# A change to a kernel

A Trainium2 kernel in raw Bass. Each change is traced through the code before it is run; then its result is given, and at the end why.

## The inputs

The reference program's inputs, by name, type and shape:

~~~text
L0_attn_a_x: float32 [8, 512, 128]
L0_attn_a_Wq: float32 [128, 128]
L0_attn_a_bq: float32 [128]
L0_attn_a_Wk: float32 [128, 128]
L0_attn_a_bk: float32 [128]
L0_attn_a_Wv: float32 [128, 128]
L0_attn_a_bv: float32 [128]
L0_attn_a_Wo: float32 [128, 128]
L0_attn_a_bo: float32 [128]
L0_attn_a_alpha: float32 [16, 5]
L0_attn_a_phi: float32 [16, 5]
L0_attn_a_temperature: float32 [1]
L0_attn_a_gamma: float32 [128]
L0_attn_a_beta: float32 [128]
L0_attn_b_Wq: float32 [128, 128]
L0_attn_b_bq: float32 [128]
L0_attn_b_Wk: float32 [128, 128]
L0_attn_b_bk: float32 [128]
L0_attn_b_Wv: float32 [128, 128]
L0_attn_b_bv: float32 [128]
L0_attn_b_dist_emb: float32 [511, 8]
L0_ffn_W_router: float32 [128, 8]
L0_ffn_W_up: float32 [8, 128, 512]
L0_ffn_W_down: float32 [8, 512, 128]
L0_ffn_W_sh_up: float32 [128, 512]
L0_ffn_W_sh_down: float32 [512, 128]
~~~

## The kernel

This version passes the check below. Parts that the changes do not touch are left out, as marked.

~~~python
from contextlib import ExitStack
import numpy as np
import concourse.bass as bass
from concourse import mybir
F32 = mybir.dt.float32
BF16 = mybir.dt.bfloat16
I32 = mybir.dt.int32
U32 = mybir.dt.uint32
ALU = mybir.AluOpType
ACT = mybir.ActivationFunctionType
AX = mybir.AxisListType
P = 128
B, L, D = 8, 512, 128
H, HD = 16, 8
QT = L // P
NT = B * QT
HG = 4
NG = B * H // HG
GPB = H // HG
# ... lines 20 to 36 left out
ROWS = ODD + NR
# ... lines 38 to 41 left out
def build(nc, a):
    ctx = ExitStack()
    with ctx:
        dram = {
            n: nc.dram_tensor(n, (B * H, NR, L), BF16, kind="Internal").ap()
            for n in ("qa_parts", "ka_parts", "qb_parts", "kb_parts")
        }
        dram["xn"] = nc.dram_tensor("xn", (NT * P, D), F32, kind="Internal").ap()
        dram["ys"] = nc.dram_tensor("ys", (TILES * P, D), F32, kind="Internal").ap()
        dram["t_parts"] = nc.dram_tensor("t_parts", (NR, 2, WIN), BF16, kind="Internal").ap()
        dram["v_b"] = nc.dram_tensor("v_b", (B, P, GPB * QT * HG * VW), F32, kind="Internal").ap()
        def sb(c, name, shape, dt=F32):
            return c.enter_context(nc.sbuf_tensor(name, shape, dt))
        def ps(c, name, shape, dt=F32):
            return c.enter_context(nc.psum_tensor(name, shape, dt))
        held = []
        def sem(c, name):
            held.append(nc.alloc_semaphore(name=name))
            return held[-1]
# ... lines 61 to 64 left out
        dram["wave_out"] = nc.dram_tensor("wave_out", (NG + 1, P, L), F32, kind="Internal").ap()
# ... lines 66 to 68 left out
        with ExitStack() as c:
# ... lines 70 to 72 left out
            with ExitStack() as c2:
                X = sb(c2, "X", [P, NT, D])
                project_block(nc, sb, ps, sem, "a", a, X, V, ident, mv, rstd, dram, params, bound)
            wave_attention(nc, sb, ps, sem, a, V, ident, dram, params, bound)
        X = sb(ctx, "X2", [P, NT, D])
        wave_output(nc, sb, ps, sem, a, X, ident, mv, rstd, dram)
        layer_norm(nc, sb, sem, "lnf1", X, mv, rstd)
        experts(nc, sb, ps, sem, "f1", a, X, ident, mv, rstd, dram)
        clear_semaphores()
        with ExitStack() as c:
            tables = Tables(c, sb, sem)
            project_block(nc, sb, ps, sem, "b", a, X, None, ident, mv, rstd, dram, None, None, tables)
# ... lines 85 to 104 stand in the diff
        var = sb(c, name + "_var", [P, NT])
        root = sb(c, name + "_root", [P, NT])
        t1 = sb(c, name + "_t1", [P, NT])
        t2 = sb(c, name + "_t2", [P, NT])
        stat = sem(c, name + "_stat")
        aggr = sem(c, name + "_aggr")
        var_ready = sem(c, name + "_var_ready")
        root_ready = sem(c, name + "_root_ready")
        step = sem(c, name + "_step")
        block = c.enter_context(nc.Block())
        @block.vector
        def _(dve):
            for t in range(NT):
                dve.bn_stats(stats[:, t, :], src[:, t, :]).then_inc(stat, 1)
            for t in range(NT):
                dve.wait_ge(stat, t + 1)
                dve.bn_aggr(mv[:, t, :], stats[:, t, :]).then_inc(aggr, 1)
            dve.wait_ge(aggr, NT)
            dve.tensor_scalar(var[:], mv[:, :, 1], 1e-5, None, ALU.add).then_inc(var_ready, 1)
            dve.wait_ge(root_ready, 1)
            dve.reciprocal(t1[:], root[:]).then_inc(step, 1)
            dve.wait_ge(step, 1)
            dve.tensor_tensor(t2[:], t1[:], t1[:], ALU.mult).then_inc(step, 1)
            dve.wait_ge(step, 2)
            dve.scalar_tensor_tensor(out=t2[:], in0=t2[:], scalar=-0.5, in1=var[:],
                                     op0=ALU.mult, op1=ALU.mult).then_inc(step, 1)
            dve.wait_ge(step, 3)
            dve.tensor_scalar(t2[:], t2[:], 1.5, None, ALU.add).then_inc(step, 1)
            dve.wait_ge(step, 4)
            dve.tensor_tensor(rstd[:], t1[:], t2[:], ALU.mult).then_inc(step, 1)
        @block.scalar
        def _(act):
            act.wait_ge(var_ready, 1)
            act.activation(root[:], var[:], ACT.Sqrt).then_inc(root_ready, 1)
def project_block(nc, sb, ps, sem, layer, a, X, V, ident, mv, rstd, dram, params, bound, tables=None):
# ... lines 140 to 142 left out
    NS = len(sides)
    SPLIT = (0, 2 * QT, NT)
    with ExitStack() as c:
# ... lines 146 to 203 left out
        stored = [[sem(c, f"{layer}_stored{s}{u}") for u in range(2)] for s in range(NS)]
# ... lines 205 to 210 left out
        block = c.enter_context(nc.Block())
        nload = 6 + (3 if wave else 0)
        each = 16 * len(PLACES[LEFT])
        @block.sync
        def _(sp):
            x = a["x"].rearrange("b (t p) d -> b p t d", p=P)
            def load_x(b):
                sp.dma_start(X[:, b * QT:(b + 1) * QT, :], x[b]).then_inc(x_loaded[b], 16)
            def send(b):
                u = b % 2
                for s, (_, dst, order) in enumerate(sides):
                    for w, first, step, count in PLACES[order]:
# ... lines 223 to 227 left out
                        ).then_inc(stored[s][u], 16)
# ... lines 229 to 238 left out
            for t, src in ((wq, "wq"), (wk, "wk"), (wv, "wv")):
                sp.dma_start(t[:], a[layer + "_" + src]).then_inc(small, 16)
            for t, src in ((bq, "bq"), (bk, "bk")):
                sp.dma_start(t[:], a[layer + "_" + src]).then_inc(small, 16)
# ... lines 243 to 249 left out
            if not wave:
                sp.wait_ge(tables.zeroed, 1)
# ... lines 252 to 265 left out
            for u in range(2):
                if not wave:
                    sp.wait_ge(v_stored[u], 16 * (B // 2))
                for s in range(NS):
                    sp.wait_ge(stored[s][u], each * (B // 2))
            if wave:
                sp.wait_ge(t_stored, 32 * len(PLACES[LEFT]))
        @block.vector
        def _(dve):
            def statistics(k):
                lo, hi = SPLIT[k], SPLIT[k + 1]
                some = slice(lo, hi)
                for t in range(lo, hi):
                    if wave and t % QT == 0:
                        dve.wait_ge(x_loaded[t // QT], 16)
                    dve.bn_stats(stats[:, t, :], X[:, t, :]).then_inc(stat, 1)
# ... lines 282 to 298 left out
            def normalise(b):
                if b >= 2:
                    dve.wait_ge(xT_ps, b - 1)
                for t in range(b * QT, (b + 1) * QT):
                    dve.tensor_scalar(xn[:, b % 2, t % QT, :], X[:, t, :], mv[:, t, 0:1], rstd[:, t:t + 1],
# ... lines 304 to 314 left out
            def residues(b):
                u = b % 2
                for s in range(NS):
                    dve.wait_ge(high, b * NS + s + 1)
                    if wave:
                        dve.tensor_reduce(top[:, s, b:b + 1], full[s][:, u, :], AX.X, ALU.max,
# ... lines 321 to 323 left out
            def lows(b):
                u = b % 2
                for s in range(NS):
                    dve.wait_ge(mid, b * NS + s + 1)
                    if b >= 2:
                        dve.wait_ge(stored[s][u], each * (b // 2))
# ... lines 330 to 362 left out
            if wave:
                dve.wait_ge(topped, NS * B)
                dve.tensor_reduce(topr[:], top[:], AX.X, ALU.max).then_inc(topped, 1)
# ... lines 366 to 383 left out
        if not wave:
            @block.gpsimd
            def _(pool):
                pool.memset(tables.T[:], 0.0).then_inc(tables.zeroed, 1)
        if wave:
            @block.gpsimd
            def _(pool):
                pool.memset(ident[:], 0.0).then_inc(made, 1)
                pool.memset(t_full[:], 0.0).then_inc(t_clear, 1)
                pool.wait_ge(made, 1)
                pool.affine_select(out=ident[:], in_=ident[:], compare_op=ALU.not_equal, fill=1.0,
                                   base=0, pattern=[[-1, P]], channel_multiplier=1).then_inc(ident_made, 1)
                pool.wait_ge(t_loaded, 32)
                pool.tensor_scalar(t_full[:], t_full[:], SHARP, None, ALU.mult).then_inc(t_step, 1)
                pool.wait_ge(t_step, 1)
                pool.tensor_copy(t_part["h"][:], t_full[:]).then_inc(t_step, 1)
                pool.wait_ge(t_step, 2)
                pool.tensor_tensor(t_rest[:], t_full[:], t_part["h"][:], ALU.subtract).then_inc(t_step, 1)
                pool.wait_ge(t_step, 3)
                pool.tensor_copy(t_part["m"][:], t_rest[:]).then_inc(t_step, 1)
                pool.wait_ge(t_step, 4)
                pool.tensor_tensor(t_rest[:], t_rest[:], t_part["m"][:], ALU.subtract).then_inc(t_step, 1)
                pool.wait_ge(t_step, 5)
                pool.tensor_copy(t_part["l"][:], t_rest[:]).then_inc(t_step, 1)
                pool.wait_ge(topped, NS * B + 1)
                pool.partition_all_reduce(topa[:], topr[:], P, bass.bass_isa.ReduceOp.max).then_inc(topped, 1)
                pool.wait_ge(topped, NS * B + 2)
                pool.tensor_tensor(bound[:], topa[:, 0:1], topa[:, 1:2], ALU.mult).then_inc(topped, 1)
        @block.scalar
        def _(act):
# ... lines 414 to 417 left out
            def take_rows(b):
# ... lines 419 to 421 left out
                act.copy(xnT[:, b % 2, :], psT[:, b % 2, :]).then_inc(xT, 1)
            def take_side(b, s):
# ... lines 424 to 435 left out
                if b >= 2:
                    act.wait_ge(stored[s][u], each * (b // 2))
                act.copy(part[s, "h"][:, u, :], full[s][:, u, :]).then_inc(high, 1)
            def take_rest(b, s):
                act.wait_ge(residue, b * NS + s + 1)
                act.copy(part[s, "m"][:, b % 2, :], rest[s][:, b % 2, :]).then_inc(mid, 1)
# ... lines 442 to 453 left out
        @block.tensor
        def _(pe):
# ... lines 456 to 483 left out
def wave_attention(nc, sb, ps, sem, a, V, ident, dram, params, bound):
# ... lines 485 to 491 left out
    with ExitStack() as c:
# ... lines 493 to 507 left out
        psO = ps(c, "psO", [P, L])
# ... lines 509 to 524 left out
        out_stored = sem(c, "wave_stored")
# ... lines 526 to 529 left out
        block = c.enter_context(nc.Block())
# ... lines 531 to 534 left out
        @block.sync
        def _(sp):
            for u in range(2):
                load(sp, u, u)
            def pair(gg, last):
                for u in range(2):
                    g = gg * 2 + u
                    sp.wait_ge(out_taken, g + 1 + C_TAKEN)
                    sp.dma_start(dram["wave_out"][bass.ds(g, 1), :, :].rearrange("g p n -> p (g n)"),
                                 og[:]).then_inc(out_stored, 16)
                    if not last:
                        sp.wait_ge(s_ps, (g + 1) * 2 * HG + C_SPS)
                        load(sp, g + 2, u)
            with sp.Fori(0, NG // 2 - 1) as gg:
                pair(gg, False)
            pair(NG // 2 - 1, True)
            sp.wait_ge(out_taken, NG + 1 + C_TAKEN)
            sp.dma_start(dram["wave_out"][NG, :, :], og[:]).then_inc(out_stored, 16)
            sp.wait_ge(out_stored, 16 * (NG + 1) + C_STORED)
        @block.gpsimd
        def _(pool):
            pool.tensor_copy(par[:, 0, :, :], params[:, 0, :, :]).then_inc(par_ready, 1)
            with pool.Fori(0, B) as b:
                for gi in range(GPB):
                    g, u = b * GPB + gi, gi % 2
                    pool.wait_ge(out_ps, g - 1 + C_OUT)
                    pool.sem_inc(pool_step, 1)
                    pool.tensor_copy(Vg[:, u, :, :, :], V[:, bass.ds(g, 1), :, :, :]
                                     .rearrange("p a q h d -> p (a q) h d")).then_inc(v_ready, 1)
                    pool.wait_ge(par_ready, g + 1)
                    for h in range(HG):
                        pool.wait_ge(summed, (g * HG + h) * 2 - 2 + C_SUMMED)
                        for f in range(PE_F):
                            ins = pool.tensor_tensor(diag[:, h % 2, f, :], ident[:],
                                                     par[:, u, 1, h * NF + f:h * NF + f + 1]
                                                     .to_broadcast((P, P)), ALU.mult)
                        ins.then_inc(diag_ready, 1)
                        if h == 1:
                            pool.wait_ge(added, g * HG * ADDS + C_ADDED)
                            pool.wait_ge(cut, g * HG * NF + C_CUT)
                            pool.sem_inc(pool_step, 1)
                            pool.tensor_copy(par[:, 1 - u, :, :], params[:, (gi + 1) % GPB, :, :]
                                             ).then_inc(par_ready, 1)
            pool.wait_ge(out_ps, NG - 1 + C_OUT)
            pool.tensor_copy(Vg[:, 0, :, :, :], V[:, NG, :, :, :]).then_inc(v_ready, 1)
        @block.tensor
        def _(pe):
            for credit, n in ((s_ps, C_SPS), (s_ready, C_SREADY), (turned, C_TURNED), (last_turned, C_LAST), (cut, C_CUT), (sine, C_SINE),
                              (used, C_USED), (summed, C_SUMMED), (added, C_ADDED), (diag_ready, C_DIAG),
                              (out_ps, C_OUT), (out_taken, C_TAKEN),
                              (out_stored, C_STORED)):
# ... lines 586 to 593 left out
            def values(g, slot, heads):
# ... lines 595 to 598 left out
                for kt in range(QT):
                    for h in heads:
                        row = h * (P // HG)
                        mm = pe.matmul(psO[row:row + VW, :],
# ... lines 603 to 644 left out
        @block.scalar
        def _(act):
            def take_scores(n, u, h, ng, half, general):
# ... lines 648 to 650 left out
                if general:
                    act.copy(s[:, h % SR, cols], psS[:].rearrange("p a n -> p (a n)")).then_inc(s_ready, 1)
# ... lines 653 to 670 left out
            def outputs(g):
                act.wait_ge(out_ps, g + 1 + C_OUT)
                act.wait_ge(out_stored, g * 16 + C_STORED)
                act.copy(og[:], psO[:]).then_inc(out_taken, 1)
            def pair(gg, last, general):
                for u in range(2):
                    g = gg * 2 + u
                    for h in range(HG):
                        n = g * HG + h
                        final = last and u == 1 and h == HG - 1
                        more = not (last and u == 1 and h >= HG - 2)
                        for f in range(NF):
# ... lines 683 to 685 left out
                            if f == NF - 1 and not final and not general and (h + 1) % HG in ACT_LAST:
# ... lines 687 to 712 left out
        @block.vector
        def _(dve):
# ... lines 715 to 730 left out
            def make_angles(n, u, h, gs, general):
                dve.wait_ge(s_ready, gs + (h + 1) * 2 + C_SREADY)
                per_head = NF - 1 if general else NF - 2
                for f in range(NF + 1):
                    if f < PE_F - 1:
                        dve.wait_ge(used, (n - 2) * (PE_F - 1) + f + 1 + C_USED)
                    elif f == PE_F - 1:
                        dve.wait_ge(summed, (n - 2) * 2 + 2 + C_SUMMED)
                    elif f < NF:
# ... lines 740 to 742 left out
                    if f:
# ... lines 744 to 746 left out
                        elif f < NF:
# ... lines 748 to 766 left out
            def pair(gg, last, general):
                for u in range(2):
                    g = gg * 2 + u
                    for h in range(HG):
                        n = g * HG + h
                        final = last and u == 1 and h == HG - 1
                        nu, nh, ng = (u, h + 1, g) if h < HG - 1 else (1 - u, 0, g + 1)
                        if h == HG - 1 and not final:
                            dve.wait_ge(par_ready, g + 2)
                        if not final:
# ... lines 777 to 784 left out
            dve.memset(psO[:], 0.0).then_inc(cleared, 1)
# ... lines 786 to 795 left out
def wave_output(nc, sb, ps, sem, a, X, ident, mv, rstd, dram):
    with ExitStack() as c:
        Y = sb(c, "Y", [P, NT, D])
        with ExitStack() as c2:
# ... lines 800 to 818 left out
            block = c2.enter_context(nc.Block())
            @block.sync
            def _(sp):
                sp.sem_inc(t_ps, 1)
                sp.sem_inc(y_ready, QT)
                sp.sem_inc(o_ready, 1)
                sp.sem_inc(g_ps, 2)
                sp.dma_start(wo[:], a["wo"]).then_inc(loaded, 16)
                sp.dma_start(bo[:], a["bo"].to_broadcast((P, D))).then_inc(loaded, 16)
                sp.dma_start(X[:], a["x"].rearrange("b (t p) d -> p (b t) d", p=P)).then_inc(loaded, 16)
                with sp.Fori(0, B // 2) as bb:
                    for u in range(2):
                        sp.wait_ge(g_ps, bb * 2 + u + 1)
                        sp.dma_start(o[:, u, :, :], dram["wave_out"][bass.ds((bb * 2 + u) * GPB + 1, GPB), :, :]
                                     .rearrange("g p n -> p g n")).then_inc(o_loaded[u], 16)
                sp.wait_ge(loaded, 48)
            @block.scalar
            def _(act):
                with act.Fori(0, B) as b:
                    act.wait_ge(t_ps, b + 2)
                    act.copy(oT[:], psT[:]).then_inc(t_ready, 1)
            @block.tensor
            def _(pe):
                pe.wait_ge(loaded, 48)
                with pe.Fori(0, B // 2) as bb:
                    for u in range(2):
                        b = bb * 2 + u
                        pe.wait_ge(o_loaded[u], bb * 16 + 16)
                        pe.wait_ge(o_ready, b + 1)
                        for qt in range(QT):
                            for g in range(GPB):
                                mm = pe.transpose(psG[:, qt, g, :, :].rearrange("p h n -> p (h n)"),
                                                  o[:, u, g, qt * P:(qt + 1) * P], ident[:])
                        mm.then_inc(g_ps, 1)
                        pe.wait_ge(o_ready, b + 2)
                        for qt in range(QT):
                            mm = pe.transpose(psT[:, qt * P:(qt + 1) * P], oq[:, qt, :], ident[:])
                        mm.then_inc(t_ps, 1)
                        pe.wait_ge(t_ready, b + 1)
                        pe.wait_ge(y_ready, b * QT + QT)
                        for qt in range(QT):
                            mm = pe.matmul(psY[:, qt, :], oT[:, qt * P:(qt + 1) * P], wo[:], start=True, stop=True)
                        mm.then_inc(y_ps, 1)
            @block.vector
            def _(dve):
                dve.wait_ge(loaded, 48)
                with dve.Fori(0, B) as b:
                    dve.wait_ge(g_ps, b + 3)
                    dve.tensor_scalar(orec[:, 0, :, :], psG[:, :, :, :, HD].rearrange("p q g h -> p q (g h)"),
                                      1e-10, None, ALU.add).then_inc(o_sum, 1)
                    dve.wait_ge(o_sum, b + 1)
                    dve.reciprocal(orec[:, 1, :, :], orec[:, 0, :, :]).then_inc(o_rec, 1)
                    dve.wait_ge(o_rec, b + 1)
                    dve.wait_ge(t_ps, b + 1)
                    dve.tensor_tensor(oq[:].rearrange("p q (h d) -> p q h d", h=H),
                                      psG[:, :, :, :, 0:HD].rearrange("p q g h d -> p q (g h) d"),
                                      orec[:, 1, :, :].rearrange("p q (h o) -> p q h o", o=1)
                                      .to_broadcast((P, QT, H, HD)), ALU.mult).then_inc(o_ready, 1)
                    dve.wait_ge(y_ps, b + 1)
                    for qt in range(QT):
                        dve.tensor_tensor(Y[:, bass.ds(b * QT + qt, 1), :].rearrange("p a n -> p (a n)"),
                                          psY[:, qt, :], bo[:], ALU.add).then_inc(y_ready, 1)
        layer_norm(nc, sb, sem, "lny", Y, mv, rstd)
        with ExitStack() as c2:
# ... lines 883 to 886 left out
            block = c2.enter_context(nc.Block())
            HALF_T = NT // 2
            @block.sync
            def _(sp):
                sp.dma_start(gamma[:], a["gamma"].to_broadcast((P, D))).then_inc(loaded, 16)
                sp.dma_start(beta[:], a["beta"].to_broadcast((P, D))).then_inc(loaded, 16)
                sp.wait_ge(loaded, 32)
            @block.vector
            def _(dve):
                for t in range(NT):
                    dve.tensor_scalar(Y[:, t, :], Y[:, t, :], mv[:, t, 0:1], rstd[:, t:t + 1],
                                      ALU.subtract, ALU.mult).then_inc(step, 1)
                dve.wait_ge(loaded, 32)
                dve.wait_ge(step, NT)
                wide = (P, NT, D)
                dve.tensor_tensor(Y[:], Y[:], gamma[:].rearrange("p (o d) -> p o d", o=1).to_broadcast(wide),
                                  ALU.mult).then_inc(step, 1)
                dve.tensor_tensor(X[:], X[:], beta[:].rearrange("p (o d) -> p o d", o=1).to_broadcast(wide),
                                  ALU.add).then_inc(step, 1)
# ... lines 906 to 911 stand in the diff
    NSCAT = 2 * NT
    RING_Y = 8
    R_BANK, K_BANK = 2, 3
    I_BANK = 2
    U_BANKS = (4, 5, 6)
    S_BANKS = (7, 0, 1)
    TU_BANKS, TY_BANKS = (4, 5, 6), (7, 3)
    xn_d, y_d = dram["xn"], dram["ys"]
    with ExitStack() as c:
# ... lines 921 to 995 left out
        xs_loaded = [sem(c, f"{name}_xs_loaded{i}") for i in range(3)]
        xs_turned = sem(c, name + "_xs_turned")
        xsT_ready = sem(c, name + "_xsT_ready")
        wt_ready = sem(c, name + "_wt_ready")
        up = sem(c, name + "_up")
        h_ready = sem(c, name + "_h_ready")
        hT_ready = sem(c, name + "_hT_ready")
        down = sem(c, name + "_down")
        ys_ready = sem(c, name + "_ys_ready")
# ... lines 1005 to 1010 stand in the diff
            def store(g):
                sp.wait_ge(ys_ready, g + 1)
                sp.dma_start(y_d[g * GT * P:(g + 1) * GT * P, :].rearrange("(t p) d -> p t d", p=P),
                             ys[:, g % 2, :].rearrange("p (t d) -> p t d", d=D)).then_inc(ys_stored[g % 2], 16)
            sp.dma_start(wr[:], a["w_router"]).then_inc(wr_loaded, 16)
            sp.dma_start(su[:], a["w_sh_up"]).then_inc(shared_loaded, 16)
            sp.dma_start(sd[:], a["w_sh_down"]).then_inc(shared_loaded, 16)
            sp.dma_start(wu[:], a["w_up"]).then_inc(experts_loaded, 16)
            sp.dma_start(wd[:], a["w_down"]).then_inc(experts_loaded, 16)
            for b in range(B):
                sp.wait_ge(xn_ready, (b + 1) * QT)
                sp.dma_start(xn_d[b * L:(b + 1) * L, :].rearrange("(t p) d -> p t d", p=P),
# ... lines 1023 to 1028 stand in the diff
        @block.gpsimd
        def _(pool):
            pool.memset(tri[:], 1.0).then_inc(made, 1)
            pool.memset(ones[:], 1.0).then_inc(made, 1)
            pool.memset(scan[:], 0.0).then_inc(made, 1)
            pool.memset(upto[:], 0.0).then_inc(made, 1)
            pool.iota(desc[:], pattern=[[-1, E]], base=E, channel_multiplier=0,
                      allow_small_or_imprecise_dtypes=True).then_inc(made, 1)
            pool.iota(ahead[:], pattern=[[1, TILES]], base=0, channel_multiplier=0,
                      allow_small_or_imprecise_dtypes=True).then_inc(made, 1)
# ... lines 1039 to 1045 left out
            pool.affine_select(out=tri[:], in_=tri[:], compare_op=ALU.is_gt, fill=0.0, base=0,
# ... lines 1047 to 1060 left out
            for n in range(NSCAT):
                t, k = divmod(n, 2)
                if n >= RING_Y:
                    pool.wait_ge(combined, n - RING_Y + 1)
# ... lines 1065 to 1068 left out
        @block.vector
        def _(dve):
# ... lines 1071 to 1075 left out
            for t in range(NT):
                dve.tensor_scalar(xn[:, t, :], X[:, t, :], mv[:, t, 0:1], rstd[:, t:t + 1],
# ... lines 1078 to 1080 left out
            dve.tensor_reduce(top[:, 0, :], prob[:], AX.X, ALU.max).then_inc(step, 1)
# ... lines 1082 to 1086 left out
            dve.tensor_reduce(best[:, 0, :], first[:], AX.X, ALU.max).then_inc(step, 1)
# ... lines 1088 to 1093 left out
            dve.tensor_reduce(top[:, 1, :], rest[:], AX.X, ALU.max).then_inc(step, 1)
# ... lines 1095 to 1099 left out
            dve.tensor_reduce(best[:, 1, :], second[:], AX.X, ALU.max).then_inc(step, 1)
# ... lines 1101 to 1144 left out
            dve.tensor_reduce(slotf[:, 0, :], first[:], AX.X, ALU.add).then_inc(step, 1)
            dve.tensor_reduce(slotf[:, 1, :], second[:], AX.X, ALU.add).then_inc(step, 1)
# ... lines 1147 to 1155 left out
            def add_shared(b):
                dve.wait_ge(s_down, (b + 1) * HT)
                dve.tensor_tensor(X[:, b * QT:(b + 1) * QT, :], X[:, b * QT:(b + 1) * QT, :],
# ... lines 1159 to 1181 left out
            dve.tensor_reduce(owner[:], past[:], AX.X, ALU.add).then_inc(step, 1)
# ... lines 1183 to 1212 left out
            for n in range(NSCAT):
# ... lines 1214 to 1217 left out
                else:
                    dve.wait_ge(combined, n)
                dve.scalar_tensor_tensor(out=X[:, t, :], in0=yg[:, n % RING_Y, :], scalar=wts[:, k, t:t + 1],
                                         in1=X[:, t, :], op0=ALU.mult, op1=ALU.add).then_inc(combined, 1)
        @block.scalar
        def _(act):
            for b in range(B):
                act.wait_ge(t_ps, b + 1)
                act.copy(xnT[:, b, :], pp[:, b % 2, :]).then_inc(t_ready, 1)
            act.wait_ge(logits, 1)
            act.activation(prob[:], psR, ACT.Sigmoid).then_inc(prob_ready, 1)
            for n in range(B * HT):
                act.wait_ge(s_up, n + 1)
                if n >= 2:
                    act.wait_ge(s_hid, n - 1)
                act.activation(relu[:, n % 2, :], pp[:, U_BANKS[n % 3], :], ACT.Relu).then_inc(s_relued, 1)
                act.wait_ge(s_relued, n + 1)
                if n >= 2:
                    act.wait_ge(s_down, n - 1)
                act.activation(hid[:, n % 2, :], relu[:, n % 2, :], ACT.Square).then_inc(s_hid, 1)
            def take_rows(g):
                act.wait_ge(xs_turned, g + 1)
                if g >= 2:
                    act.wait_ge(up, (g - 1) * GT)
                act.copy(xsT[:, g % 2, :], pp[:, g % 2, :]).then_inc(xsT_ready, 1)
            take_rows(0)
            for i in range(TILES):
                if i % GT == 2 and i // GT + 1 < NG_T:
                    take_rows(i // GT + 1)
                act.wait_ge(h_ready, i + 1)
                if i >= 3:
                    act.wait_ge(down, i - 2)
                act.activation(hT[:, i % 3, :], h[:, i % 3, :], ACT.Square).then_inc(hT_ready, 1)
        @block.tensor
        def _(pe):
# ... lines 1253 to 1354 left out
def distance_attention(nc, sb, ps, sem, a, X, ident, dram, tables):
    PAIRS = P // 2
    NB = 2
    BH = NB * H
    NQ = B // NB * QT
    NU = NQ * QT
    CH = 4
    CP = P // CH
# ... lines 1363 to 1367 left out
    KS = QT - 1
    KB = 2
# ... lines 1370 to 1372 left out
    def ks_of(u):
        return (0, 1, 2, 0)[tile_of(u)] if u // (QT * QT) % 2 == 0 else (2, 1, 0, 2)[tile_of(u)]
    def kb_of(u):
        return (tile_of(u) + u // (QT * QT)) % 2
    def chunks(kind, u):
        return [(kind, u, k) for k in range(4)]
    def unit_head(u, q):
        c, r2 = chunks("c", u), chunks("r2", u + 1)
        if q is None:
            return [step for k in range(4) for step in (c[k], r2[k])] + chunks("r1", u + 1)
        r1 = chunks("r1", u + 1)
        return [c[0], ("pv", q, 6), ("o", q, 0), r2[0], c[1], ("pv", q, 7), r1[0], c[2], r1[1], r1[2], c[3], r1[3],
                r2[1], r2[2], r2[3], ("o", q, 1)]
    def unit_mixed(u):
        c, r1, r2 = chunks("c", u), chunks("r1", u + 1), chunks("r2", u + 1)
        return [c[0], r1[0], c[1], r1[1], r1[2], r1[3], c[2], r2[0], c[3], r2[1], r2[2], r2[3]]
    def unit_turned(u, q):
        c = chunks("c", u)
        r1, r2 = (chunks("r1", u + 1), chunks("r2", u + 1)) if q + 1 < NQ else ([], [])
        e = [("e", q, j) for j in range(NPAIR)]
        v = [("pv", q, j) for j in range(NQUAD)]
        return ([c[0]] + r1 + [c[1], e[0], e[1], c[2], e[2], e[3], v[0], e[4], e[5], v[1], c[3], e[6], e[7], v[2]] +
                r2[0:1] + [e[8], e[9], v[3]] + r2[1:2] + [e[10], e[11], v[4]] + r2[2:3] + [e[12], e[13]] + r2[3:4] +
                [v[5], e[14], e[15]])
    plan = chunks("r1", 0) + chunks("r2", 0) + unit_head(0, None)
    for q in range(NQ):
        u = q * QT
        plan += unit_mixed(u + 1) + unit_mixed(u + 2) + unit_turned(u + 3, q)
        plan += unit_head(u + QT, q) if q + 1 < NQ else [("pv", q, 6), ("o", q, 0), ("pv", q, 7), ("o", q, 1)]
    def dve_head(u, q):
        a, x = chunks("add", u), chunks("max", u)
        ctx = [("ctx", q, 0)] if q is not None else []
        return [a[0]] + ctx + [x[0], a[1], x[1], a[2], x[2], a[3], x[3]]
    def dve_mixed(u, ctx):
        a, x = chunks("add", u), chunks("max", u)
        return ctx + [a[0], a[1], x[0], x[1], a[2], a[3], x[2], x[3]]
# ... lines 1409 to 1416 stand in the diff
        dve_plan += dve_mixed(u + 1, [("ctx", q - 1, 1)] if q else []) + dve_mixed(u + 2, []) + dve_turned(u + 3, q)
        dve_plan += dve_head(u + QT, q) if q + 1 < NQ else [("ctx", q, 0), ("ctx", q, 1)]
    fills = [step for step in plan if step[0] != "pv"]
    fill = {step: n for n, step in enumerate(fills)}
    by_act = {step: n + 1 for n, step in enumerate(s for s in fills if s[0] in ("r1", "r2", "e"))}
    taken_by_dve = {"add": "c", "ctx": "o"}
    by_dve = {(taken_by_dve[kind], i, k): n + 1
              for n, (kind, i, k) in enumerate(s for s in dve_plan if s[0] in taken_by_dve)}
    def first_uses(buffer_of):
# ... lines 1426 to 1433 left out
    k_loads, k_spreads = first_uses(ks_of), first_uses(kb_of)
    def k_landed(u):
        return sum(1 for v in k_loads if v <= u and ks_of(v) == ks_of(u))
    def spread_steps():
        for kind, i in (("q", 0), ("k", 0), ("k", 1)):
            yield kind, i
        for q in range(NQ):
            u = q * QT
            yield "k", u + 2
            yield "k", u + 3
            if q + 1 < NQ:
                yield "q", q + 1
# ... lines 1446 to 1452 stand in the diff
        ks = sb(c, "ks", [ROWS, KS, BH, P], BF16)
        qb = sb(c, "qb", [ROWS, PAIRS, 2, BH], BF16)
        kb = sb(c, "kb", [ROWS, KB, PAIRS, 2, BH], BF16)
        r1 = sb(c, "r1", [P, 2, BH, P])
        S = sb(c, "S", [P, BH, L])
        W = sb(c, "W", [P, RING_W, 2, L])
        Vb = sb(c, "Vb", [P, NB, GPB, QT, HG, VW])
        mx = sb(c, "mx", [P, BH, QT])
        m = sb(c, "m", [P, BH])
# ... lines 1462 to 1468 left out
        psO = ps(c, "psDO", [P, NB, GPB, P])
        qs_loaded = [sem(c, f"qs_loaded{i}") for i in range(2)]
        ks_loaded = [sem(c, f"ks_loaded{i}") for i in range(KS)]
        v_loaded = sem(c, "vb_loaded")
        rows_zeroed = sem(c, "rows_zeroed")
        zeroed = sem(c, "zeroed")
        qb_ready = sem(c, "qb_ready")
        kb_ready = sem(c, "kb_ready")
        new_kb_ready = sem(c, "new_kb_ready")
        filled = sem(c, "filled")
# ... lines 1479 to 1484 left out
        psO_clear = sem(c, "psO_clear")
# ... lines 1486 to 1488 left out
        block = c.enter_context(nc.Block())
        def quarter(dst, src, n):
            half, odd = divmod(n, 2)
            pairs = slice(half * PAIRS // 2, (half + 1) * PAIRS // 2)
            rows = slice(odd * ODD, odd * ODD + NR)
            return (dst[rows, pairs, odd, :],
                    src[rows, :, :].rearrange("r h (n two) -> r n h two", two=2)[:, pairs, :, odd])
        @block.sync
        def _(sp):
# ... lines 1498 to 1503 left out
            def load_q(q):
                if q >= 2:
                    sp.wait_ge(filled, fill["c", (q - 2) * QT + QT - 1, 3] + 1)
                load(qs[:, q % 2, :, :], "qb_parts", q, q % QT, qs_loaded[q % 2])
            def load_k(u):
                if k_loads[u] is not None:
                    sp.wait_ge(filled, fill["c", k_loads[u], 3] + 1)
                load(ks[:, ks_of(u), :, :], "kb_parts", u // QT, tile_of(u), ks_loaded[ks_of(u)])
# ... lines 1512 to 1517 left out
            sp.wait_ge(rows_zeroed, 1)
            load_q(0)
            sp.wait_ge(rows_zeroed, 2)
            load_k(0)
            for u in (1, 2):
                sp.wait_ge(rows_zeroed, 2 + u)
                load_k(u)
            sp.wait_ge(rows_zeroed, 5)
            load_q(1)
            load_v(0)
            for u in range(NU):
# ... lines 1529 to 1531 left out
                if u % QT == QT - 1 and u // QT + 2 < NQ:
# ... lines 1533 to 1535 left out
            for landed, n in ((v_loaded, 16 * B), (qs_loaded[0], 16 * NQ), (qs_loaded[1], 16 * NQ)):
                sp.wait_ge(landed, n)
            for at in range(KS):
                sp.wait_ge(ks_loaded[at], 32 * sum(1 for u in k_loads if ks_of(u) == at))
        @block.gpsimd
        def _(pool):
            def spread_q(q):
                pool.wait_ge(qs_loaded[q % 2], 32 * (q // 2 + 1))
                for half in range(2):
                    pool.wait_ge(filled, fill["r1", q * QT - 1, 2 * half + 1] + 1)
                    for n in (2 * half, 2 * half + 1):
                        pool.tensor_copy(*quarter(qb, qs[:, q % 2, :, :], n)).then_inc(qb_ready, 1)
            def spread_k(u):
                pool.wait_ge(ks_loaded[ks_of(u)], 32 * k_landed(u))
                pool.wait_ge(filled, fill["r2", k_spreads[u], CH - 1] + 1)
                for n in range(4):
# ... lines 1552 to 1557 stand in the diff
                    spread_q(i)
                elif i in k_spreads:
                    spread_k(i)
        @block.tensor
        def _(pe):
            def free_slot(n):
                if n >= RING:
                    old = fills[n - RING]
                    if old in by_act:
# ... lines 1567 to 1570 left out
            def positions(kind, u, k):
                q, kt = u // QT, tile_of(u)
                qt = q % QT
                if kind == "r1":
# ... lines 1575 to 1577 left out
                else:
                    src, way, w0 = kb[:, kb_of(u), :, :, :], 0, L - 1 + P * qt - P * kt
                    if u in new_keys and k % 2 == 0:
                        pe.wait_ge(new_kb_ready, 4 * new_keys.index(u) + k + 2)
                    elif u in k_spreads and k % 2 == 0:
                        pe.wait_ge(kb_ready, 4 * k_order.index(u) + k + 2)
                n = fill[kind, u, k]
# ... lines 1585 to 1592 left out
                mm.then_inc(filled, 1)
            def content(u, k):
                q = u // QT
                if k == 0:
                    pe.wait_ge(act_took, by_act["r1", u, CH - 1])
                    pe.wait_ge(ks_loaded[ks_of(u)], 32 * k_landed(u))
                slot = free_slot(fill["c", u, k]).rearrange("p a (h n) -> p (a h) n", n=P)
                for j in range(HB):
                    h = k * HB + j
                    pe.matmul(slot[:, j, :], qs[:, q % 2, h, :], ks[:, ks_of(u), h, :], start=(j % HG == 0),
# ... lines 1603 to 1606 left out
                mm.then_inc(filled, 1)
            def turn(q, j):
                slot = free_slot(fill["e", q, j])
# ... lines 1610 to 1615 left out
                mm.then_inc(filled, 1)
            def values(q, j):
                i, g = divmod(j, GPB)
                pe.wait_ge(act_took, by_act["e", q, 2 * j + 1])
                if g == 0:
                    if i == 0:
                        pe.wait_ge(psO_clear, 1)
# ... lines 1623 to 1625 left out
                for kt in range(QT):
                    for h in range(HG):
                        row, pair = h * (P // HG), q * NPAIR + 2 * j + h // 2
                        mm = pe.matmul(psO[row:row + VW, i, g, :], Vb[:, i, g, kt, h, :],
# ... lines 1630 to 1632 left out
            def outputs(q, i):
                pe.wait_ge(o_taken, q * NB + i + 1)
                slot = free_slot(fill["o", q, i])
                for g in range(GPB):
                    mm = pe.transpose(slot[:, 0, g * P:(g + 1) * P], oS[:, g * P:(g + 1) * P], ident[:])
                mm.then_inc(filled, 1)
            pe.wait_ge(tables.loaded, 32)
            for kind, i, k in plan:
                if kind in ("r1", "r2"):
                    positions(kind, i, k)
                elif kind == "c":
                    content(i, k)
                elif kind == "e":
                    turn(i, k)
                elif kind == "pv":
                    values(i, k)
                elif kind == "o":
                    outputs(i, k)
        @block.scalar
        def _(act):
            def keep(kind, u, k):
                n = fill[kind, u, k]
                act.wait_ge(filled, n + 1)
                kt = tile_of(u)
                if kind == "r1":
# ... lines 1658 to 1661 left out
                    dst = r1[:, 1, :, :] if u % QT == 0 else S[:, :, kt * P:(kt + 1) * P]
                act.copy(dst[:, :, k * CP:(k + 1) * CP],
                         psR[:, n % RING, :, :].rearrange("p a (n h) -> p h (a n)", h=BH)).then_inc(act_took, 1)
            def weigh(q, j):
                n = fill["e", q, j]
                act.wait_ge(filled, n + 1)
                pair = q * NPAIR + j
                if pair >= RING_W:
                    act.wait_ge(pv, (pair - RING_W) // 2 + 1)
# ... lines 1671 to 1681 stand in the diff
                act.wait_ge(pv, q * NQUAD + (i + 1) * GPB)
                act.copy(oS[:], psO[:, i, :, :].rearrange("p g n -> p (g n)")).then_inc(o_taken, 1)
            for kind, i, k in plan:
                if kind in ("r1", "r2"):
# ... lines 1686 to 1693 stand in the diff
        def _(dve):
            def add(u, k):
                kt = tile_of(u)
                hs = slice(k * HB, (k + 1) * HB)
                part = S[:, hs, kt * P:(kt + 1) * P]
                second = r1[:, 1, hs, :] if u % QT == 0 else part
                n = fill["c", u, k]
                dve.wait_ge(filled, n + 1)
                if k == 0:
                    dve.wait_ge(act_took, by_act["r2", u, CH - 1])
                dve.tensor_tensor(part, psR[:, n % RING, :, :].rearrange("p a (h n) -> p (a h) n", n=P), second,
                                  ALU.add).then_inc(dve_took, 1)
            def maximum(u, k):
                q, kt = u // QT, tile_of(u)
                hs = slice(k * HB, (k + 1) * HB)
                dve.wait_ge(dve_took, by_dve["c", u, k])
                dve.tensor_reduce(mx[:, hs, kt], S[:, hs, kt * P:(kt + 1) * P], AX.X, ALU.max).then_inc(maxed, 1)
                if u % QT == QT - 1:
                    dve.wait_ge(maxed, 4 * u + k + 1)
                    dve.tensor_reduce(m[:, hs], mx[:, hs, :], AX.X, ALU.max).then_inc(m_ready, 1)
            def subtract(q, j):
# ... lines 1715 to 1720 stand in the diff
                n = fill["o", q, i]
                out = psR[:, n % RING, 0, :].rearrange("p (h n) -> p h n", n=P // HG)
                dve.wait_ge(filled, n + 1)
                dve.reciprocal(rec[:], out[:, :, HD]).then_inc(ctx_step, 1)
                dve.wait_ge(ctx_step, at + 1)
                dve.tensor_tensor(out[:, :, 0:HD], out[:, :, 0:HD],
                                  rec[:].rearrange("p (h a) -> p h a", a=1).to_broadcast((P, H, HD)),
                                  ALU.mult).then_inc(ctx_step, 1)
                dve.wait_ge(ctx_step, at + 2)
                dve.tensor_tensor(X[:, b * QT + qt, :].rearrange("p (h d) -> p h d", d=HD),
                                  X[:, b * QT + qt, :].rearrange("p (h d) -> p h d", d=HD), out[:, :, 0:HD],
                                  ALU.add).then_inc(dve_took, 1)
            dve.memset(qs[32:64, 0, :, :], 0.0).then_inc(rows_zeroed, 1)
# ... lines 1734 to 1739 stand in the diff
                dve.tensor_copy(*quarter(qb, qs[:, 0, :, :], n)).then_inc(qb_ready, 1)
            for u in range(2):
                dve.wait_ge(zeroed, u + 1)
# ... lines 1743 to 1751 stand in the diff
                elif kind == "max":
# ... lines 1753 to 1758 stand in the diff
          "L0_attn_a_phi", "L0_attn_a_temperature", "L0_attn_a_gamma", "L0_attn_a_beta", "L0_attn_b_bq",
          "L0_attn_b_bk", "L0_attn_b_bv", "L0_ffn_W_router"]
def kernel(**inputs):
    import concourse.bacc as _bacc
    from concourse.bass_utils import run_bass_kernel_spmd as _run
    x = {k: np.asarray(v) for k, v in inputs.items()}
    col, row = (P, 1), (1, -1)
    distance = np.arange(-(L - 1), L)
    at = MAX_POS - 1 + distance
    at = np.where(at < 0, at + 2 * MAX_POS - 1, at)
    at = np.minimum(at, 2 * MAX_POS - 2)
    table = x["L0_attn_b_dist_emb"][at].T
    data = {
        "x": x["L0_attn_a_x"],
        "temperature": x["L0_attn_a_temperature"].reshape(1, 1),
        "phi": x["L0_attn_a_phi"].reshape(row),
        "alpha": x["L0_attn_a_alpha"].reshape(row),
        "wo": x["L0_attn_a_Wo"].T,
# ... lines 1777 to 1791 left out
    data = {f"in_{k}": np.ascontiguousarray(v) for k, v in data.items()}
    nc = _bacc.Bacc("TRN2", target_bir_lowering=False, num_devices=1)
    a = {k[3:]: nc.dram_tensor(k, v.shape, mybir.dt.from_np(v.dtype), kind="ExternalInput").ap()
         for k, v in data.items()}
    a["out"] = nc.dram_tensor("out_dram", (B, L, D), F32, kind="ExternalOutput").ap()
# ... lines 1797 to 1799 left out
~~~

## The check

Each version is built for the chip and then run in the instruction-level simulator with its race detector on. The run must end, and the outputs must be finite and agree with the reference within bounds. A version can fail by a data race, a semaphore race, a deadlock, NaN or inf, wrong values, a read of memory that it has not written, or a refusal by the build. The simulator fills memory that was never written with NaN and refuses most reads of bytes that still belong to an earlier tile.

## Change 1, to the kernel above

~~~diff
--- before.py
+++ after.py
@@ -85,20 +85,11 @@
             distance_attention(nc, sb, ps, sem, a, X, ident, dram, tables)
         layer_norm(nc, sb, sem, "lnf2", X, mv, rstd)
         experts(nc, sb, ps, sem, "f2", a, X, ident, mv, rstd, dram)
-        last_block(nc, sem, a, X)
 class Tables:
     def __init__(self, c, sb, sem):
         self.T = sb(c, "T", [ROWS, 2, WIN], BF16)
         self.zeroed = sem(c, "t_windows_zeroed")
         self.loaded = sem(c, "t_windows_loaded")
-def last_block(nc, sem, a, X):
-    with ExitStack() as c:
-        stored = sem(c, "out_stored")
-        block = c.enter_context(nc.Block())
-        @block.sync
-        def _(sp):
-            sp.dma_start(a["out"].rearrange("b (t p) d -> p (b t) d", p=P), X[:]).then_inc(stored, 16)
-            sp.wait_ge(stored, 16)
 def layer_norm(nc, sb, sem, name, src, mv, rstd):
     with ExitStack() as c:
         stats = sb(c, name + "_stats", [P, NT, 6])
@@ -906,6 +897,7 @@
                 dve.wait_ge(step, NT + 2)
                 dve.tensor_tensor(X[:], X[:], Y[:], ALU.add).then_inc(step, 1)
 def experts(nc, sb, ps, sem, name, a, X, ident, mv, rstd, dram):
+    final = name == "f2"
     GT = 4
     NG_T = TILES // GT
     PAD = 16
@@ -1005,6 +997,7 @@
         ys_stored = [sem(c, f"{name}_ys_stored{i}") for i in range(2)]
         gathered = [sem(c, f"{name}_gathered{i}") for i in range(RING_Y)]
         combined = sem(c, name + "_combined")
+        out_stored = sem(c, name + "_out_stored")
         block = c.enter_context(nc.Block())
         @block.sync
         def _(sp):
@@ -1023,6 +1016,12 @@
                              xn[:, b * QT:(b + 1) * QT, :]).then_inc(xn_stored, 16)
             for g in range(NG_T):
                 store(g)
+            if final:
+                out = a["out"].rearrange("b (t p) d -> b p t d", p=P)
+                for b in range(B):
+                    sp.wait_ge(combined, 2 * QT * (b + 1))
+                    sp.dma_start(out[b], X[:, b * QT:(b + 1) * QT, :]).then_inc(out_stored, 16)
+                sp.wait_ge(out_stored, 16 * B)
             sp.wait_ge(xn_stored, 16 * B)
             for i in range(2):
                 sp.wait_ge(ys_stored[i], 16 * (NG_T // 2))
@@ -1409,8 +1408,10 @@
     def dve_turned(u, q):
         a, x = chunks("add", u), chunks("max", u)
         s = [("sub", q, j) for j in range(NPAIR)]
-        return ([a[0], x[0], s[0], s[1], a[1], s[2], s[3], x[1], a[2], s[4], s[5], x[2], s[6], s[7], a[3],
-                 s[8], s[9], x[3]] + s[10:])
+        new = q + 1 < NQ and (q + 1) % QT == 0
+        k0, k1 = ([("kb", v, n) for n in range(4)] if new else [] for v in (u + 1, u + 2))
+        return ([a[0], x[0], s[0], s[1], a[1], s[2], s[3], x[1], a[2], s[4], s[5], x[2], s[6], s[7]] + k0 + [a[3],
+                 s[8], s[9], x[3]] + s[10:] + k1)
     dve_plan = dve_head(0, None)
     for q in range(NQ):
         u = q * QT
@@ -1446,7 +1447,6 @@
     spreads = list(spread_steps())
     k_order = [u for kind, u in spreads if kind == "k"]
     new_keys = [u for u in range(QT * QT, NU) if u % (QT * QT) < 2]
-    quarters = {(u // QT - 1, 2 + 6 * (u % QT) + n): (u, n) for u in new_keys for n in range(4)}
     with ExitStack() as c:
         T = tables.T
         qs = sb(c, "qs", [ROWS, 2, BH, P], BF16)
@@ -1552,6 +1552,11 @@
                     pool.tensor_copy(*quarter(kb[:, kb_of(u), :, :, :], ks[:, ks_of(u), :, :], n)).then_inc(kb_ready, 1)
             for i in range(KB):
                 pool.memset(kb[:, i, :, :, :], 0.0).then_inc(zeroed, 1)
+            pool.wait_ge(zeroed, KB)
+            pool.wait_ge(rows_zeroed, 3)
+            pool.memset(ks[32:64, 2, :, :], 0.0).then_inc(rows_zeroed, 1)
+            pool.memset(qs[32:64, 1, :, :], 0.0).then_inc(rows_zeroed, 1)
+            pool.wait_ge(rows_zeroed, 5)
             pool.wait_ge(kb_ready, 8)
             for kind, i in spreads[3:]:
                 if kind == "q":
@@ -1671,11 +1676,6 @@
                 act.activation(W[:, pair % RING_W, :, :].rearrange("p a n -> p (a n)"),
                                psR[:, n % RING, :, :].rearrange("p a n -> p (a n)"),
                                ACT.Exp, scale=1.0 / SHARP).then_inc(act_took, 1)
-            def spread_new(u, n):
-                if n == 0:
-                    act.wait_ge(ks_loaded[ks_of(u)], 32 * k_landed(u))
-                    act.wait_ge(filled, fill["r2", k_spreads[u], CH - 1] + 1)
-                act.copy(*quarter(kb[:, kb_of(u), :, :, :], ks[:, ks_of(u), :, :], n)).then_inc(new_kb_ready, 1)
             def take(q, i):
                 if q or i:
                     act.wait_ge(filled, fill["o", q - (i == 0), 1 - i] + 1)
@@ -1686,8 +1686,6 @@
                     keep(kind, i, k)
                 elif kind == "e":
                     weigh(i, k)
-                    if (i, k) in quarters:
-                        spread_new(*quarters[i, k])
                 elif kind == "pv" and k % GPB == GPB - 1:
                     take(i, k // GPB)
         @block.vector
@@ -1715,6 +1713,11 @@
                 dve.wait_ge(m_ready, 4 * q + j // 4 + 1)
                 for h in (2 * j, 2 * j + 1):
                     dve.tensor_scalar(S[:, h, :], S[:, h, :], m[:, h:h + 1], None, ALU.subtract).then_inc(shifted, 1)
+            def spread_new(u, n):
+                if n == 0:
+                    dve.wait_ge(ks_loaded[ks_of(u)], 32 * k_landed(u))
+                    dve.wait_ge(filled, fill["r2", k_spreads[u], CH - 1] + 1)
+                dve.tensor_copy(*quarter(kb[:, kb_of(u), :, :, :], ks[:, ks_of(u), :, :], n)).then_inc(new_kb_ready, 1)
             def context(q, i):
                 at = (q * NB + i) * 2
                 b, qt = q // QT * NB + i, q % QT
@@ -1734,6 +1737,7 @@
             dve.memset(ks[32:64, 0, :, :], 0.0).then_inc(rows_zeroed, 1)
             dve.memset(ks[32:64, 1, :, :], 0.0).then_inc(rows_zeroed, 1)
             dve.memset(qb[:], 0.0).then_inc(qb_clear, 1)
+            dve.memset(psO[:], 0.0).then_inc(psO_clear, 1)
             dve.wait_ge(qb_clear, 1)
             dve.wait_ge(qs_loaded[0], 32)
             for n in range(4):
@@ -1743,9 +1747,6 @@
                 dve.wait_ge(ks_loaded[ks_of(u)], 32)
                 for n in range(4):
                     dve.tensor_copy(*quarter(kb[:, kb_of(u), :, :, :], ks[:, ks_of(u), :, :], n)).then_inc(kb_ready, 1)
-            dve.memset(ks[32:64, 2, :, :], 0.0).then_inc(rows_zeroed, 1)
-            dve.memset(qs[32:64, 1, :, :], 0.0).then_inc(rows_zeroed, 1)
-            dve.memset(psO[:], 0.0).then_inc(psO_clear, 1)
             for kind, i, k in dve_plan:
                 if kind == "add":
                     add(i, k)
@@ -1753,6 +1754,8 @@
                     maximum(i, k)
                 elif kind == "sub":
                     subtract(i, k)
+                elif kind == "kb":
+                    spread_new(i, k)
                 else:
                     context(i, k)
 INPUTS = ["L0_attn_a_x", "L0_attn_a_bq", "L0_attn_a_bk", "L0_attn_a_bv", "L0_attn_a_bo", "L0_attn_a_alpha",
~~~

### Trace

1. The hunks in order.
 - `last_block` and its call go; with them go a block, a semaphore `out_stored` and the only store to `a["out"]`.
 - `experts` gains `final`, a semaphore `{name}_out_stored`, and eight stores of `X` to `out` on SP gated by `combined`.
 - `dve_turned` gains `k0`, `k1` steps of kind `"kb"`; `quarters` goes.
 - Pool gains memsets of `ks[32:64, 2]` and `qs[32:64, 1]` with `rows_zeroed` waits.
 - ACT loses `spread_new` and its call; DVE gains `spread_new`, writing `kb`, reading `ks`, incrementing `new_kb_ready`.
 - DVE's `psO` memset moves up; its two row memsets go; the dispatch gains `elif kind == "kb"`.

2. Output store. `HALF`-free arithmetic: QT = 4, NT = 32, NSCAT = 64. SP waits `combined, 2 * QT * (b + 1)`: 8 for b=0, 40 for b=4, 64 for b=7. Pool's loop states `t, k = divmod(n, 2)`; the DVE loop's own lines 1214 to 1217 are left out, but it uses `wts[:, k, t:t + 1]`, and `X[:, t, :]` is written with `combined` incremented once per n. Value 8 means n = 0..7, so tiles 0..3, which is `X[:, 0:4]`. Value 64 means tiles 28..31 are done. The count fits exactly.

3. Can `combined` reach 8 with some n unfinished? `dve.wait_ge(combined, n)` stands before each instruction on the else branch, and every `combined` increment is on a DVE compute instruction of one in-order queue, so the increments are serial. Each later update touches a higher tile than the stored range, so the DMA's read meets no later write. The earlier `add_shared` write of the same tile is an input to the combine in the same queue; the waits between are in unseen lines and not altered. The store's maximum sum is 8 × 16 = 128, and only `16 * B` = 128 is waited for, so no intermediate value is trusted. The Trainium skill's DMA page says that only the full count shows that all data landed, which is what this waits for.

4. Could SP's new waits block something that `combined` needs? All `store(g)` calls are issued before the loop, and all `xn_d` stores before those. What follows is only waiting. The gathers depend on `ys_stored` and `xn_stored` completions, which need no further SP issue. No cycle. Shapes: `out[b]` is [128, 4, 128] and `X[:, b*QT:(b+1)*QT, :]` is the same. `experts` is called with `"f2"` last, so the store runs; with `"f1"` the new semaphore is simply unused. The first group of phases holds one semaphore more than before; the second trades the removed `out_stored` for the new one. The total stands in left-out lines.

5. Row zeroing. DVE increments `rows_zeroed` to 1 (qs slot 0), 2 (ks 0), 3 (ks 1). Pool runs `pool.wait_ge(rows_zeroed, 3)` and only then memsets ks 2 (value 4) and qs 1 (value 5). SP waits 1, 2, then `2 + u` = 3 and 4, then 5. Can value 4 be met by the wrong increment? DVE's three are all in before Pool's first. Between Pool's two memsets, the GPSIMD page has each core take its share in queue order and an instruction complete only when all eight cores are done, so the first completes no later than the second. Value 4 therefore stands for ks 2.

6. Startup cycle? Pool needs `zeroed` 2 (its own) and DVE's three memsets, which wait for nothing among the printed lines. DVE next waits for `qs_loaded[0]`, needing value 1; then `zeroed` and `ks_loaded` of u = 0 and 1, needing 2 and 3. SP's load for u=2 waits for Pool's value 4, but loads for 0 and 1 were issued before it. Pool's `wait_ge(kb_ready, 8)` follows its memsets and DVE delivers 8. It advances. Operands are SBUF bf16 starting at partition 32, legal for Pool.

7. `psO` memset on DVE, moved before the loads. `psO` is [128, 2·4·128] fp32 = 4096 bytes, exactly two banks, shared with nothing. PE's first `values` still has `pe.wait_ge(psO_clear, 1)`, and ACT reads it only after `pv`. Moving the write earlier is safe after the previous block's end.

8. Which keys does the new plan name? NQ = 16, NU = 64; `new_keys` = 16, 17, 32, 33, 48, 49. `dve_turned(u + 3, q)` at q=3 gets u=15: `(q + 1) % QT == 0`, so v = 16 and 17. At q=7: 32, 33. At q=11: 48, 49. At q=15 `q + 1 < NQ` fails. The order 16 n0..3, then 17 n0..3 matches PE's `4 * new_keys.index(u) + k + 2`. `by_dve` filters on `taken_by_dve`, so `"kb"` does not shift `dve_took`; the dispatch meets `"kb"` before the `else`. `act_took` never counted the copies that leave ACT.

9. Deadlock between DVE and PE at q=3? DVE's `k0` follows s[7] and precedes a[3]. It waits for `filled` past r2 of `k_spreads[16]`; `tile_of` is left out, but that key is an earlier u, at most 15, whose r2 ends in `unit_mixed(14)`, before `unit_turned(15, 3)`. It also waits for `ks_loaded` of 16. SP's loop lines are left out. The old ACT copy for 16 stood after `("e", 3, 2)`, which PE fills ahead of v[0], e[4] and c[3]; its copies stalled ACT and thereby those values, so that load could not depend on later fills. The DVE wait stands at the same stretch, after x[2]. For 17 the old spot was e 8; the new one is after s[15], no stricter on SP.

10. PE side: r2[0] of 16 comes after v[2], e[7]. e[0]..e[7] need subtractions s[0]..s[7], all ahead of `k0`. c[3] needs no `k0`. r2 k=0 waits for 2 and k=2 for 4, supplied in one burst. e[8] onward needs s[8].., after a[3], whose c[3] is already filled. For 17, r2 is in `unit_head(16, 3)`, after e[15]; `k1` follows s[15]. `a[0]` of u=16 follows `k1` on DVE, and `k1` needs no fill from unit 16. Both directions advance.

11. Overwrites. DVE writes `kb[kb_of(16)]` only after the last r2 on that buffer filled, and PE had waited for Pool's writes there. A later Pool spread waits for r2 of the key before it, which follows `new_kb_ready`. The ks slot is reloaded after `fill["c", k_loads[u], 3] + 1`; c of 16 stands after r2 of 16 in `plan`, and r2 k=2 waits for all four copies, so DVE's read is over. The copy itself has one SBUF input, the same `quarter` form as DVE's initial spreads.

12. Weighing. The riskiest new access is DVE's `kb`/`ks` copy, closed by `filled` past the prior r2 and by PE's `new_kb_ready` waits; next is the early store of `X`, closed by the serial `combined` count. Nothing traced breaks. The remaining doubt lies in the left-out combine lines, SP load order and semaphore total. The forecast is a pass.

Verdict before the run: it passes the check (chance of passing: 88 in 100).

### Result

The version passed the check.

## Why change 1 passed

A near version failed with a data race:

~~~text
RaceCondition: Serialization hazard (Pool instruction with Q7 core 0 writing SBUF partitions 32-47 then Pool instruction with Q7 core 2 writing SBUF partitions 32-47): the earlier instruction is Pool instruction #619 and engine Pool is only synchronized with Pool instructions through #618 when the current instruction issues; two Q7 cores both reading, or both writing, the same 16 SBUF partitions at the same time can corrupt data and hang the Pool engine (seen on trn2 hardware). Make the Pool engine wait for the earlier instruction's completion before it issues the current one.
Earlier instruction:
[cut]
~~~

From that version to this one:

~~~diff
--- before.py
+++ after.py
@@ -1557,4 +1557,5 @@
             pool.memset(ks[32:64, 2, :, :], 0.0).then_inc(rows_zeroed, 1)
             pool.memset(qs[32:64, 1, :, :], 0.0).then_inc(rows_zeroed, 1)
+            pool.wait_ge(rows_zeroed, 5)
             pool.wait_ge(kb_ready, 8)
             for kind, i in spreads[3:]:
~~~

The place most easily broken is the handover on Pool from the moved row memsets to its first spread. `pool.memset(qs[32:64, 1, :, :], 0.0)` starts at partition 32, so core 0 writes 32-47. A spread's quarter starting at partition 0 has core 2 on 32-47. The message states the rule: two Q7 cores must not both read or both write the same 16 partitions at once. The GPSIMD page adds that consecutive Pool instructions are no barrier between cores.

`pool.wait_ge(rows_zeroed, 5)` keeps it right: the fifth increment is the qs memset's completion.

Without it, the near version had Pool synchronised only through #618, with #619 open. Likely #618 is the `ks` slot 2 memset and #619 the `qs` memset. `pool.wait_ge(kb_ready, 8)` counts DVE copies. The first spread, `spread_k(2)`, waits for `ks_loaded`, and SP issues that load after `sp.wait_ge(rows_zeroed, 2 + u)` with u = 2, value 4. That covers the ks memset but not the qs one.

The same rule gives `pool.wait_ge(zeroed, KB)` its use: it parts the kb memsets, whose operand starts at partition 0, from memsets starting at 32. Leaving that wait out is not run. The two row memsets both start at 32, so their core maps agree.

On a chip. No chip run of this version is shown, and a pass in the simulator leaves that open.

The trace in hindsight. No single step decided it: steps 2 to 11 closed the output store and the move from ACT to DVE, with one slip in step 9, but the trace reached the pass without the handover risk. Step 5 relied on in-order cores for value 4 and never asked which core writes which partitions. Step 6 passed from the memsets to `kb_ready` without naming `pool.wait_ge(rows_zeroed, 5)`.

Step 12's "The riskiest new access is DVE's `kb`/`ks` copy" is false: the near run puts it at the Pool memset before the first spread. Step 9 is also wrong that the old copies held v[0]: its `act_took` wait is for e[1], which ACT takes before the first copy. The first held is v[1], which waits for e[3] and stands ahead of c[3], so the conclusion about c[3] stands.

Recounted and right: 8, 40 and 64 for `combined`, 128 for the output, six new keys, 4096 bytes of `psO`.

Steps 2, 3 and 9 leaned on left-out lines: the combine's other branch, `tile_of` and SP's load loop. The pass settles their doubts, and the semaphore total, for the simulator.

To carry over. When work moves onto Pool, compare the start partitions of neighbouring Pool instructions that write, or both read, the same 16 partitions. Where the starts differ, find a wait that covers the last earlier instruction, not just the one before it.
